# A change to a kernel

A Trainium2 kernel in Tile. Each change is traced through the code before it is run; then its result is given, and at the end why.

## The inputs

From the reference program:

~~~python
kernel_name = 'mk_xattn_ffn_d2_seqx_r4_1d46a8'
~~~

The reference program's inputs, by name, type and shape:

~~~text
x: float32 [2, 1024, 256]
ctx_1024: float32 [2, 77, 256]
fside_1x1xSxS2_0: float32 [1, 1, 1024, 77]
mask_BxSxS2_if1: int32 [2, 1024, 77]
L0_xattn_Wq: float32 [256, 256]
L0_xattn_Wk: float32 [256, 256]
L0_xattn_Wv: float32 [256, 256]
L0_xattn_Wo: float32 [256, 256]
L0_ffn_router_w: float32 [32, 256]
L0_ffn_router_bias: float32 [32]
L0_ffn_gate_w: float32 [32, 128, 256]
L0_ffn_up_w: float32 [32, 128, 256]
L0_ffn_down_w: float32 [32, 256, 128]
L0_ffn_sgate_w: float32 [512, 256]
L0_ffn_sup_w: float32 [512, 256]
L0_ffn_sdown_w: float32 [256, 512]
L1_xattn_Wq: float32 [256, 256]
L1_xattn_bq: float32 [256]
L1_xattn_Wk: float32 [256, 256]
L1_xattn_bk: float32 [256]
L1_xattn_Wv: float32 [256, 256]
L1_xattn_bv: float32 [256]
L1_xattn_Wo: float32 [256, 256]
L1_xattn_bo: float32 [256]
L1_ffn_gate_w: float32 [8, 256]
L1_ffn_gate_b: float32 [8]
L1_ffn_expert_bias: float32 [8]
L1_ffn_w1: float32 [8, 256, 1024]
L1_ffn_b1: float32 [8, 1024]
L1_ffn_w2: float32 [8, 1024, 256]
L1_ffn_b2: float32 [8, 256]
~~~

## The kernel

This version passes the check below. Parts that the changes do not touch are left out, as marked.

~~~python
from contextlib import ExitStack
import concourse.bass as bass
import concourse.bass_isa as bass_isa
import concourse.tile as tile
from concourse import mybir
from concourse.masks import make_identity
from concourse._compat import with_exitstack
F32 = mybir.dt.float32
I32 = mybir.dt.int32
BF16 = mybir.dt.bfloat16
F16 = mybir.dt.float16
AF = mybir.ActivationFunctionType
ALU = mybir.AluOpType
AX = mybir.AxisListType
PSUM = bass.MemoryType.PSUM
P = 128
D = 256
KC = D // P
B = 2
S = 1024
N = B * S
NT = N // P
# ... lines 23 to 26 left out
HG = 8
NG = H // HG
SK = 77
RW = HG * SK
NV = (RW + P - 1) // P
# ... lines 32 to 37 left out
VW = DH + 1
VSEG = [(0, 3, 0), (1, 3, 3 * VW), (3, 3, 6 * VW), (4, 3, 9 * VW), (6, 2, 12 * VW)]
VC = 14 * VW
RUNS = [(0, 4), (4, 4), (8, 4), (12, 4)]
NSD = 1
BT = 2
EPS = 1e-5
class Step:
    def __init__(self, eng, cost, need=(), acq=(), rel=(), ev=(), lat=0.0, wait=True):
        self.eng, self.cost, self.lat, self.wait = eng, cost, lat, wait
        self.need, self.acq, self.rel, self.ev = need, acq, rel, ev
def _on(eng):
# ... lines 50 to 55 stand in the diff
        self.bufs = {k: [0.0] * n for k, n in caps.items()}
        self.events, self.free, self.chains = {}, {}, []
    def add(self, prio, gen, after=0.0):
        self.chains.append([prio, gen, after, next(gen, None)])
    def start(self, c):
        st = c[3]
        t = max(c[2], self.free.get(st.eng, 0.0))
        for e in st.need:
            t = max(t, self.events.get(e, FAR))
        for b in st.acq:
            t = max(t, min(self.bufs[b], default=FAR))
        return t
    def run(self):
        while True:
# ... lines 70 to 84 stand in the diff
                self.bufs[b].remove(min(self.bufs[b]))
            c[3] = next(c[1], None)
            self.free[st.eng] = t + st.cost
            end = t + st.cost + st.lat + HOP
            for b in st.rel:
                self.bufs[b].append(end)
            for e in st.ev:
# ... lines 92 to 94 left out
def tile_xattn_ffn(ctx: ExitStack, tc: tile.TileContext, t_in, out):
    nc = tc.nc
    const = ctx.enter_context(tc.tile_pool(name="const", bufs=1))
    small = ctx.enter_context(tc.tile_pool(name="small", bufs=4))
# ... lines 99 to 103 left out
    ctxT = const.tile([P, KC, B, SK], F32, tag="ctx", name="ctx")
    def load_x(t0, t1):
        nc.sync.dma_start(x[:, t0:t1, :], t_in["x"][:, t0:t1, :])
# ... lines 107 to 123 left out
    vm = const.tile([P, B * NG, VC // VW], F32, tag="vm", name="vm")
    selv = const.tile([SK, NV, P], F16, tag="selv", name="selv")
# ... lines 126 to 134 left out
    def value_constants():
        yield POOL(0.8)
        vmask = const.tile([P, NV, HG], F32, tag="vmask", name="vmask")
        nc.gpsimd.memset(vmask, 1.0)
        nc.gpsimd.affine_select(
            out=vmask, in_=vmask, compare_op=ALU.is_ge, fill=0.0,
            base=0, pattern=[[P, NV], [-SK, HG]], channel_multiplier=1,
        )
        nc.gpsimd.affine_select(
            out=vmask, in_=vmask, compare_op=ALU.is_ge, fill=0.0,
            base=SK - 1, pattern=[[-P, NV], [SK, HG]], channel_multiplier=-1,
        )
        yield POOL(0.8)
        for j, (h0, nh, c0) in enumerate(VSEG):
            c = c0 // VW
            nc.gpsimd.tensor_copy(
                vm[:, :, c : c + nh], vmask[:, j, None, h0 : h0 + nh].to_broadcast([P, B * NG, nh])
            )
        yield DVE(0.5, ev=["selv"])
        sf = selv.rearrange("p j r -> p (j r)")
        nc.vector.memset(sf[:, RW:], 0.0)
        nc.vector.tensor_copy(
            sf[:, :RW].rearrange("p (h k) -> p h k", k=SK),
            ident[:SK, None, :SK].to_broadcast([SK, HG, SK]),
        )
    def other_constants(wk):
        def counted(dst, pattern, base, mult, nm):
            ii = wk.tile(dst.shape, I32, tag="cnt_" + nm, name=nm + "i", bufs=1)
            nc.gpsimd.iota(ii, pattern=pattern, base=base, channel_multiplier=mult)
            return dst, ii
        yield POOL(1.5)
# ... lines 166 to 173 left out
        yield POOL(0.6)
# ... lines 175 to 192 left out
    def load(shape, src, nm):
        d = const.tile(shape, F32, tag=nm, name=nm)
        nc.sync.dma_start(d, src)
        return d
    def ln_begin(t0, nt):
        d = dict(t0=t0, nt=nt)
        for nm, sh in (("st", [P, nt, 6]), ("mv", [P, nt, 2]), ("v", [P, nt]), ("r0", [P, nt]), ("q", [P, nt])):
            d[nm] = small.tile(sh, F32, tag=f"ln{nm}{nt}", name="ln" + nm)
        return d
    def ln_stats(d, i):
        nc.vector.bn_stats(d["st"][:, i, :], x[:, d["t0"] + i, :])
    def ln_aggr(d):
        for i in range(d["nt"]):
            nc.vector.bn_aggr(d["mv"][:, i, :], d["st"][:, i, :])
    def ln_var(d):
        nc.vector.tensor_scalar(d["v"], d["mv"][:, :, 1], EPS, None, ALU.add)
    def ln_root(d):
        nc.gpsimd.tensor_tensor(d["r0"], d["v"], nhalf[:, : d["nt"]], ALU.pow)
    def ln_newton(d, i, eng=None):
        r0, q, eng = d["r0"], d["q"], eng or nc.vector
        if i == 0:
            eng.tensor_tensor(q, r0, r0, ALU.mult)
        elif i == 1:
            eng.tensor_tensor(q, q, d["v"], ALU.mult)
        elif i == 2:
            eng.tensor_scalar(q, q, -0.5, 1.5, ALU.mult, ALU.add)
        else:
            eng.tensor_tensor(q, r0, q, ALU.mult)
    def ln_shift(d):
        nc.vector.scalar_tensor_tensor(d["r0"], d["mv"][:, :, 0], -1.0, d["q"], ALU.mult, ALU.mult)
    def ln_apply(d, i, dst, on_dve=False):
        if on_dve:
            nc.vector.tensor_scalar(
                dst, x[:, d["t0"] + i, :], d["mv"][:, i, 0:1], d["q"][:, i : i + 1],
# ... lines 227 to 229 left out
        nc.scalar.activation(
            dst, x[:, d["t0"] + i, :], AF.Identity,
            bias=d["r0"][:, i : i + 1], scale=d["q"][:, i : i + 1],
        )
    def rows_of(dst, t0, nt):
        return dst[t0 * P : (t0 + nt) * P, :].rearrange("(i p) d -> p i d", p=P)
    def pow2(bound, pool, nm, least):
        n = bound.shape[1]
        b = pool.tile([P, n], F32, tag=nm + "b", name=nm + "b")
        nc.vector.tensor_scalar(b, bound, least, None, ALU.max)
        e = pool.tile([P, n], I32, tag=nm + "e", name=nm + "e")
        nc.vector.tensor_scalar(e, b.bitcast(I32), 0x7F800000, None, ALU.bitwise_and)
        s = pool.tile([P, 2, n], F32, tag=nm + "s", name=nm + "s")
        nc.vector.tensor_scalar(
            s[:, 0, :].bitcast(I32), e, -1.0, float((127 + 127 + 14) << 23), ALU.mult, ALU.add
# ... lines 245 to 262 stand in the diff
        nc.sync.dma_start(v, vec.partition_broadcast(3))
        yield DVE(1.3)
        parts = []
        for i in range(3):
            p = pool.tile([3, D], BF16, tag=f"tr_p{i}", name=f"{nm}p{i}")
            nc.vector.tensor_copy(p, v)
            if i < 2:
                nc.vector.tensor_tensor(v, v, p, ALU.subtract)
            parts.append(p)
        yield POOL(0.2)
        r = o[nm] = const.tile([P, D], BF16, tag=nm, name=nm)
        nc.gpsimd.memset(r, 0.0)
        yield DVE(1.5)
        for i in range(3):
            nc.vector.scalar_tensor_tensor(
                r[:3], parts[i], rowsel[:3, i : i + 1], r[:3], ALU.mult, ALU.add
            )
    def attn_prep(l, o, ap, wk, ps, tag, w, maski=None):
        o["wq"], o["wo"] = w[:, 0], w[:, 3]
        if l == 1:
            yield DVE(0.7)
            o["mask"] = ap.tile([P, NT, SK], BF16, tag="negm", name="negm")
            nc.vector.tensor_scalar(o["mask"], maski, 0.0, -(2.0 ** 100), ALU.is_equal, ALU.mult)
        yield PE(4.0, acq=[tag])
        pk = ps.tile([P, NG, B * SK], F32, tag=tag, name="pk")
# ... lines 288 to 292 left out
                    start=(kc == 0), stop=(kc == KC - 1),
                )
        if l == 0:
            kT = pk
        else:
            yield ACT(0.7, rel=[tag])
            kT = wk.tile([P, NG, B * SK], F32, tag="kT", name="kT", bufs=1)
# ... lines 300 to 321 stand in the diff
        yield ACT(0.5, ev=["sq"])
        k16 = wk.tile([P, 2, NG, B * SK], F16, tag="k16", name="k16", bufs=1)
        nc.scalar.activation(k16[:, 0], kT, AF.Copy, scale=sk)
        yield DVE(0.4, rel=[tag] if l == 0 else [])
        nc.vector.scalar_tensor_tensor(k16[:, 1], kT, sk, k16[:, 0], ALU.mult, ALU.subtract)
        KS = ap.tile([KR, NP, 2, B * SK], F16, tag="KS", name=f"KS{l}")
        o["KS"] = KS
        for j0 in range(0, NP, 3):
            n = min(3, NP - j0)
            yield PE(0.13 * n, acq=[tag])
            pr = ps.tile([KR, 3, B * SK], F32, tag=tag, name="pr")
# ... lines 333 to 345 left out
    def attn_prep_v(l, o, ap, wk, ps, tag, w):
        yield PE(3.4, acq=[tag])
        pv = ps.tile([SK, B, D], F32, tag=tag, name="pv")
        for b in range(B):
            for kc in range(KC):
                nc.tensor.matmul(
                    pv[:, b], ctxT[:, kc, b, :], w[:, 2, kc, :], start=(kc == 0), stop=(kc == KC - 1)
                )
        yield DVE(0.6 if l == 0 else 1.2, rel=[tag] if l == 1 else [])
        if l == 0:
            v = pv
# ... lines 357 to 367 stand in the diff
        nc.scalar.activation(v16[:, 0], vf, AF.Copy, scale=sv[:SK])
        yield DVE(0.6, rel=[tag] if l == 0 else [])
        nc.vector.scalar_tensor_tensor(v16[:, 1], vf, sv[:SK], v16[:, 0], ALU.mult, ALU.subtract)
        yield POOL(1.0)
        VB = ap.tile([P, 2, B * NG, VC], F16, tag="VB", name=f"VB{l}")
        nq, nseg = B * NG, VC // VW
        vmf = vm.rearrange("p q h -> p (q h)")
# ... lines 375 to 378 left out
        for hl in range(2):
            for b in range(B):
                yield PE(0.5, acq=[tag], need=["selv"])
                pr = ps.tile([P, NG, nseg, DH], F32, tag=tag, name="pr")
                vq = v16[:, hl].rearrange("p (b g h d) -> p b g h d", b=B, g=NG, d=DH)
                for j, (h0, nh, c0) in enumerate(VSEG):
# ... lines 385 to 387 left out
                    )
                yield DVE(0.55, rel=[tag], ev=["VB"] if hl and b else [])
                c = slice(b * NG * nseg, (b + 1) * NG * nseg)
                nc.vector.tensor_tensor(
                    parts[hl][:, c, :DH], pr.rearrange("p g h d -> p (g h) d"),
                    vmf[:, c, None].to_broadcast([P, NG * nseg, DH]), ALU.mult,
# ... lines 394 to 400 stand in the diff
        BW = BT * P
        per = BT * NG
        QS, outs = {}, {}
        p16s = [work.tile([P, 2, NV * P], F16, tag=f"p16_{i}", name="p16", bufs=1) for i in range(3)]
        for p16 in p16s:
            nc.gpsimd.memset(p16[:, :, RW:], 0.0)
        turns = [0]
        def gathers(ms):
            first = True
            for m in ms:
                for k in range(TOPK):
                    for i in range(BT):
                        t = BT * m + i
                        yield POOL(
                            1.2, need=["yd"] if first else [],
                            ev=[("gx", m)] if (k, i) == (TOPK - 1, BT - 1) else [],
                        )
                        first = False
                        nc.gpsimd.indirect_dma_start(
                            x[:, t, :], None, yd,
                            bass.IndirectOffsetOnAxis(ap=sli[:, t, k : k + 1], axis=0),
                            compute_op=ALU.add,
# ... lines 423 to 434 stand in the diff
            ln_var(d)
            yield POOL(0.65)
            ln_root(d)
            yield DVE(0.95)
# ... lines 439 to 445 stand in the diff
            yield PE(0.43, acq=["mm"], rel=["lnh"])
            pt = ps_mm.tile([P, BT, KC, P], F32, tag="mm", name="pt")
            for i in range(BT):
                for kc in range(KC):
                    nc.tensor.transpose(pt[:, i, kc, :], h[:, i, kc * P : (kc + 1) * P], ident)
            yield ACT(0.48, acq=["hT"], rel=["mm"])
            hT = work.tile([P, BT, KC, P], F32, tag="hT", name="hT", bufs=2)
            nc.scalar.copy(hT, pt)
            yield PE(1.92, acq=["mm"], rel=["hT"])
            pq = ps_mm.tile([P, NG, BW], F32, tag="mm", name="pq")
            for g in range(NG):
                for kc in range(KC):
                    nc.tensor.matmul(
                        pq[:, g, :].rearrange("p (i c) -> p i c", i=BT),
                        op["wq"][:, kc, g * P : (g + 1) * P], hT[:, :, kc, :],
                        start=(kc == 0), stop=(kc == KC - 1 and l == 0),
                    )
                if l == 1:
                    nc.tensor.matmul(
                        pq[:, g, :], op["bq3"][:, g * P : (g + 1) * P], ones_b[:, :BW],
                        start=False, stop=True,
                    )
            yield ACT(0.57, need=["sq"], acq=["q16"])
            q16 = work.tile([P, 2, NG, BW], F16, tag="q16", name="q16", bufs=2)
            nc.scalar.activation(q16[:, 0], pq, AF.Copy, scale=op["sq"])
            yield DVE(0.66, rel=["mm"])
            nc.vector.scalar_tensor_tensor(q16[:, 1], pq, op["sq"], q16[:, 0], ALU.mult, ALU.subtract)
            c = slice(m * BW, (m + 1) * BW)
            yield SYNC(0.2, lat=2.4, rel=["q16"])
            for hl in range(2):
                nc.sync.dma_start(qd[hl, :, c].rearrange("(g p) c -> p g c", p=P), q16[:, hl])
            yield SYNC(0.2, lat=2.4, acq=["QS"], ev=[("QS", m)])
            q = QS[m] = work.tile([KR, NP, BW], F16, tag="QS", name="QS", bufs=2)
            for i, hl in enumerate((0, 0, 1)):
# ... lines 480 to 482 left out
        def unit(t, g):
            u = t * NG + g
            m = t // BT
            yield PE(
                0.51, need=["KS", ("QS", m)] + ([("sc", u - 1)] if u else []), acq=["sc"],
                ev=[("sc", u)], rel=["QS"] if u % per == per - 1 else [],
            )
            KS, q = op["KS"], QS[m]
            sc = ps_sc.tile([P, HG, P], F32, tag="sc", name="sc")
            c = slice((t % BT) * P, (t % BT + 1) * P)
            for i in range(2):
                for j in range(2):
                    pr = 4 * g + 2 * i + j
                    nc.tensor.matmul(
                        sc[:, 2 * (2 * i + j) : 2 * (2 * i + j) + 2, :SK], q[:, pr, c],
# ... lines 498 to 500 left out
                if l == 1:
                    nc.tensor.matmul(
                        sc[:, 4 * i : 4 * i + 4, :SK], ident_b,
                        op["mask"][:, t : t + 1, :].to_broadcast([P, HG // 2, SK]),
                        start=False, stop=True,
                    )
            sck = sc[:, :, :SK]
            mx = small.tile([P, HG], F32, tag="mx", name="mx", bufs=8)
            mxb = mx[:, :, None].to_broadcast([P, HG, SK])
            if l == 0:
                yield DVE(0.71, acq=["a"], rel=["sc"])
                a = work.tile([P, HG, SK], F32, tag="a", name="a", bufs=5)
                nc.vector.scalar_tensor_tensor(
                    a, sck, op["beta"], op["bias"][:, t % TPB, None, :].to_broadcast([P, HG, SK]),
# ... lines 515 to 517 left out
                nc.vector.tensor_reduce(mx, a, AX.X, ALU.max)
                yield POOL(1.31)
                nc.gpsimd.tensor_tensor(a, a, mxb, ALU.subtract)
            else:
                yield DVE(0.71)
                nc.vector.tensor_reduce(mx, sck, AX.X, ALU.max)
                yield DVE(0.71, acq=["a"], rel=["sc"])
                a = work.tile([P, HG, SK], F32, tag="a", name="a", bufs=5)
# ... lines 526 to 529 left out
            yield ACT(0.61, acq=["p16"])
            p16 = p16s[turns[0] % 3]
            turns[0] += 1
            nc.scalar.copy(p16[:, 0, :RW], af)
            yield POOL(1.31, rel=["a"])
            nc.gpsimd.tensor_tensor(p16[:, 1, :RW], af, p16[:, 0, :RW], ALU.subtract)
            yield SYNC(0.1, lat=2.6, acq=["pT"], rel=["p16"])
            pT = work.tile([P, 2 * NV, P], F16, tag="pT", name="pT", bufs=5)
            nc.sync.dma_start_transpose(pT, p16.rearrange("p a c -> p (a c)"))
            yield PE(0.37, need=["VB"], acq=["po"], rel=["pT"])
            qi = (t // TPB) * NG + g
            VB = op["VB"]
            po = ps_o.tile([P, HG, VW], F32, tag="po", name="po")
            pf = po.rearrange("p h d -> p (h d)")
            order = [(j, 0, 0) for j in (0, 2, 4, 1, 3)]
            order += [(j, a, b) for j in range(NV) for a, b in ((0, 1), (1, 0))]
            for n, (j, a, b) in enumerate(order):
                r = min(P, RW - j * P)
                h0, nh, c0 = VSEG[j]
                nc.tensor.matmul(
                    pf[:, h0 * VW : (h0 + nh) * VW], pT[:r, a * NV + j, :],
# ... lines 551 to 555 left out
            nc.vector.reciprocal(rs, po[:, :, DH])
            yield DVE(
                0.2, acq=["oN"] if g == 0 else [], need=[("o", u - 1)] if g else [],
                rel=["po"], ev=[("o", u)],
            )
            if g == 0:
                outs[t] = work.tile([P, D], F32, tag="oN", name="oN")
            nc.vector.tensor_tensor(
                outs[t][:, g * P : (g + 1) * P].rearrange("p (h d) -> p h d", d=DH),
                po[:, :, :DH], rs[:, :, None].to_broadcast([P, HG, DH]), ALU.mult,
            )
        def output(t):
            yield PE(0.22, need=[("o", t * NG + g) for g in range(NG)], acq=["mm"], rel=["oN"])
            o = outs.pop(t)
            pt = ps_mm.tile([P, KC, P], F32, tag="mm", name="pt")
            for kc in range(KC):
                nc.tensor.transpose(pt[:, kc, :], o[:, kc * P : (kc + 1) * P], ident)
            yield ACT(0.27, acq=["oT"], rel=["mm"])
            oT = work.tile([P, KC, P], F32, tag="oT", name="oT")
            nc.scalar.copy(oT, pt)
            yield PE(1.4, need=["wo"], acq=["mm"], rel=["oT"])
            pw = ps_mm.tile([P, D], F32, tag="mm", name="pw")
            for kc in range(KC):
                nc.tensor.matmul(
                    pw, oT[:, kc, :], op["wo"][:, kc, :], start=(kc == 0), stop=False
                )
            if l == 1:
                nc.tensor.matmul(pw, ones_b[:, :P], op["bo3"], start=False, stop=False)
            nc.tensor.matmul(pw, ident, x[:, t, :], start=False, stop=True)
            yield ACT(0.27, rel=["mm"], ev=[("x", t)])
            nc.scalar.copy(x[:, t, :], pw)
        ahead = 8
        if l == 1:
            plan.add(-20, gathers(range(NT // BT)))
        for m in range(NT // BT):
            plan.add(per * m - ahead, block(m))
        for t in range(NT):
            for g in range(NG):
                plan.add(t * NG + g, unit(t, g))
            plan.add(t * NG + 3, output(t))
    def rank(k, g, t0, nt, work, ps, tag):
        ne, kk, mask = k["ne"], k["kk"], k["mask"]
        mk = mask[:, t0 : t0 + nt, :]
        yield PE(0.3, acq=[tag], need=["consts"] + ([("ms", g - 1)] if g else []))
        R = ps.tile([P, nt, ne], F32, tag="mm", name="R")
        mms = [(0, ustr, mk)]
# ... lines 602 to 608 left out
        for n, (t, a, b) in enumerate(mms):
            nc.tensor.matmul(R[:, t:, :], a, b, start=(n == 0), stop=(n == len(mms) - 1))
        big = 0.17 if kk > 1 else 0.1
        yield DVE(big, ev=[("ms", g)])
        with nc.allow_low_precision(reason="integers up to 16"):
            nc.vector.tensor_reduce(
                k["msum"][:, g, :], mk.rearrange("p t e -> p e t"), AX.X, ALU.add
            )
        yield DVE(big, rel=[tag])
        Vm = k["Vm"][:, t0 : t0 + nt, :]
        nc.vector.scalar_tensor_tensor(Vm, R, 1.0, mk, ALU.add, ALU.mult)
        yield DVE(1.1 if kk > 1 else 0.15)
        m = work.tile([P, nt, 8], F32, tag=f"mr{ne}", name="mr", bufs=2)
        if kk > 1:
            V = work.tile([P, nt, ne], F32, tag=f"Vr{ne}", name="Vr", bufs=2)
            nc.vector.tensor_tensor(V, mk, ebase[:, None, :].to_broadcast([P, nt, ne]), ALU.mult)
# ... lines 625 to 627 left out
        else:
            nc.vector.tensor_reduce(m[:, :, 0:1], Vm, AX.X, ALU.add)
        yield DVE(0.5, ev=[("pf", g)])
# ... lines 631 to 636 left out
    def places(k, g, t0, nt):
# ... lines 638 to 641 left out
        yield DVE(size, need=[("pf", g), "consts"])
# ... lines 643 to 645 left out
        yield DVE(size, ev=[("oa", g)], rel=["route"])
# ... lines 647 to 652 left out
    def slots(k, ng, work, ps, tag):
        ne, kk, ns, mask = k["ne"], k["kk"], k["ns"], k["mask"]
        yield PE(0.3, acq=[tag])
        cnt = ps.tile([ne, P], F32, tag="mm", name="cnt")
# ... lines 657 to 660 left out
        yield DVE(0.7, rel=[tag])
# ... lines 662 to 666 left out
        yield PE(0.3, acq=[tag])
        po = ps.tile([P, 2, ne], F32, tag="mm", name="po")
        nc.tensor.matmul(po, cb, uu[:ne, :, :ne], start=True, stop=True)
        yield DVE(0.15, rel=[tag])
        off = work.tile([P, 2, ne], F32, tag=f"off{ne}", name="off", bufs=1)
        nc.vector.tensor_copy(off, po)
# ... lines 673 to 682 left out
        nc.vector.tensor_reduce(es_, ce, AX.X, ALU.add)
        nc.vector.tensor_tensor(Vm, V, Vm, ALU.add)
        nc.vector.tensor_scalar(es_, es_, float(ne - 1), None, ALU.min)
        yield PE(0.3, acq=[tag], ev=["pe"], wait=False)
        pe = ps.tile([1, P], F32, tag="mm", name="pe")
# ... lines 688 to 693 left out
        if kk == 1:
            nc.vector.tensor_reduce(m[:, :, 0:1], Vm, AX.X, ALU.add)
# ... lines 696 to 701 left out
        yield DVE(0.2, need=["pe"], rel=[tag], wait=False)
        nc.vector.tensor_copy(k["ei"], pe)
        parts = [
            (g, i, min(8, nt * kk)) for g, (_, nt) in enumerate(RUNS) for i in range(0, nt * kk, 8)
        ]
        for q, (g, i0, n) in enumerate(parts):
            yield DVE(ns * n * 0.00055, acq=["ob"])
            ob = k["pool"].tile([P, 2, D], F32, tag="lnh", name="ob", bufs=2)
# ... lines 710 to 717 left out
            yield PE(0.06 * n, need=[("oa", g)], acq=[] if q else [tag], rel=["ob"], wait=last)
            if q == 0:
                mp = ps.tile([P, ns], F32, tag="mm", name="mp")
# ... lines 721 to 725 left out
        yield DVE(0.4, rel=[tag])
        nc.vector.tensor_copy(k["tok"], mp)
        nc.vector.tensor_scalar(k["gi"], k["tok"], -1.0, 0.0, ALU.add, ALU.max)
    def slot_tiles(pool, ne, kk, ns):
        k = dict(ne=ne, kk=kk, ns=ns, pf={}, pool=pool)
# ... lines 731 to 737 left out
        k["oa"] = [
            pool.tile([P, P, nt * kk], F16, tag=f"oa{ne}_{g}", name="oa")
            for g, (_, nt) in enumerate(RUNS)
        ]
        return k
    def shared_weights(o, wk, wsh, wr):
        m = pers.tile([P, 2, 4], F32, tag="wsm", name="wsm")
        for i in range(3):
            yield DVE(1.1)
            nc.vector.tensor_reduce(
                m[:, 0, i : i + 1], wsh[:, i, :], AX.X, ALU.max, apply_absolute_value=True
            )
# ... lines 750 to 756 stand in the diff
        nc.vector.tensor_scalar(il, inv, 2.0 ** -11, None, ALU.mult)
        gu = pers.tile([P, 1], F32, tag="wgu", name="wgu")
        nc.vector.tensor_scalar(gu, m[:, 1, 0:1], m[:, 1, 1:2], 65536.0, ALU.mult, ALU.mult)
        sh, ih = pow2(gu, pers, "shs", 2.0 ** -60)
        o["ig"] = il[:, 0:1]
        o["cu"] = pers.tile([P, 1], F32, tag="wcu", name="wcu")
# ... lines 763 to 766 left out
        yield DVE(0.3, ev=["wr"])
# ... lines 768 to 771 left out
        nc.vector.tensor_scalar(rf[0], wr, sc[:, 3:4], None, ALU.mult)
        nc.vector.scalar_tensor_tensor(rf[1], wr, sc[:, 3:4], rf[0], ALU.mult, ALU.subtract)
        for i in range(3):
            for c in (slice(0, 512), slice(512, 1024)):
                yield ACT(0.6)
                nc.scalar.activation(wsh[:, i, c], wsh[:, i, c], AF.Copy, scale=sc[:, i : i + 1])
                yield ACT(0.5)
                nc.scalar.copy(w16[:, 0, i, c], wsh[:, i, c])
                yield POOL(1.1)
                nc.gpsimd.tensor_tensor(
                    w16[:, 1, i, c], wsh[:, i, c], w16[:, 0, i, c], ALU.subtract
                )
    HL = ((0, 0), (0, 1), (1, 0))
    def turned(h, ps):
        pt = ps.tile([P, 2, D], F32, tag="mm", name="pt")
        for a in range(2):
            for kc in range(KC):
                nc.tensor.transpose(
# ... lines 790 to 798 stand in the diff
        ln_var(d)
        yield POOL(0.97)
        ln_root(d)
        yield DVE(0.95)
# ... lines 803 to 812 stand in the diff
            for a in range(2):
                ln_apply(d, i + a, h[:, a, :], late)
            yield SYNC(0.1, wait=False)
            nc.sync.dma_start(rows_of(hd[:, :D], t0 + i, 2), h)
            yield PE(0.43, acq=[tag], rel=["rlnh"])
            pt = turned(h, ps)
            yield ACT(0.57)
            hi = hT[:, i : i + 2, 0].rearrange("p i c n -> p i (c n)")
            nc.scalar.activation(hi, pt, AF.Copy, scale=2.0 ** 11)
            yield DVE(0.66, rel=[tag])
            nc.vector.scalar_tensor_tensor(
                hT[:, i : i + 2, 1].rearrange("p i c n -> p i (c n)"), pt, 2.0 ** 11, hi,
                ALU.mult, ALU.subtract,
            )
        yield PE(0.7, need=["wr"], acq=[tag])
        pl = ps.tile([P, nt, E0], F32, tag="mm", name="pl")
        for i in range(nt):
            for n, (a, b) in enumerate(HL):
                for kc in range(KC):
                    nc.tensor.matmul(
                        pl[:, i, :], hT[:, i, a, kc, :], o["wr"][:, b, kc, :],
# ... lines 834 to 837 left out
        yield DVE(0.6, rel=[tag])
# ... lines 839 to 843 left out
        nc.vector.tensor_reduce(m, s, AX.X, ALU.max)
# ... lines 845 to 849 left out
        nc.vector.tensor_reduce(sm, s, AX.X, ALU.add)
        nc.vector.reciprocal(sm, sm)
        p = sc[:, ts, :E0]
# ... lines 853 to 855 left out
        for i in range(nt):
            nc.vector.max(mx[:, i, :], sc[:, t0 + i, :E0])
# ... lines 858 to 860 left out
        for i in range(nt):
            nc.vector.match_replace(left[:, i, :], m8[:, t0 + i, :], sc[:, t0 + i, :], -8.0)
        nc.vector.tensor_scalar(mask[:, ts, :], left[:, :, :E0], -7.0, None, ALU.is_lt)
    def gates0(k, t0, nt):
# ... lines 865 to 867 left out
        nc.vector.tensor_reduce(sm, k["m8"][:, ts, :4], AX.X, ALU.add)
        nc.vector.tensor_scalar(sm, sm, 1e-12, None, ALU.max)
        nc.vector.reciprocal(sm, sm)
        nc.vector.tensor_tensor(
            k["G"][:, ts, :], k["sc"][:, ts, :E0], sm[:, :, None].to_broadcast([P, nt, E0]), ALU.mult
# ... lines 873 to 876 left out
    def shared_products(o, hT, i, c, dst):
        for q, (a, b) in enumerate(HL):
            for kc in range(KC):
                nc.tensor.matmul(
                    dst.rearrange("p (t n) -> p t n", t=4),
                    o["w"][:, b, i, kc * HS0 + c * P : kc * HS0 + (c + 1) * P],
                    hT[:, :, a, kc, :],
                    start=(q == 0 and kc == 0), stop=(q == 2 and kc == KC - 1),
                )
    def shared_gate(o, hT, sg, ps, tag, nm):
        for c in range(0, NHC, 2):
            yield PE(2.56, acq=[tag])
            pg = ps.tile([P, 2, 512], F32, tag=tag, name="pg")
            for a in range(2):
                shared_products(o, hT, 0, c + a, pg[:, a, :])
            yield ACT(1.0, rel=[tag], ev=[nm] if c + 2 == NHC else [])
            nc.scalar.activation(sg[:, c : c + 2, :], pg, AF.Silu, scale=o["ig"])
    def shared_rest(o, hT, sg, wk, ps, tag, bank, done, nm=None):
        w16 = o["w"]
        for c in range(NHC):
            if sg is None:
                yield PE(1.28, acq=[bank])
                pg = ps.tile([P, 512], F32, tag=tag, name="pg")
                shared_products(o, hT, 0, c, pg)
# ... lines 901 to 905 left out
            yield PE(1.28, acq=[bank] if c else [bank, "h16"], need=[nm] if nm else [])
            pu = ps.tile([P, 512], F32, tag=tag, name="pu")
            shared_products(o, hT, 1, c, pu)
# ... lines 909 to 916 left out
        for i in range(0, 4, 2):
            yield PE(2.6, acq=[bank], rel=["h16"] if i else [])
            py = ps.tile([P, 2, D], F32, tag=tag, name="py")
            for a in range(2):
                for q, (u, v) in enumerate(HL):
# ... lines 922 to 927 left out
            yield from done(i, py)
    def experts0(k, w0, es, hook):
        work = es.enter_context(tc.tile_pool(name="f0s", bufs=3))
# ... lines 931 to 933 left out
        ps_o = es.enter_context(tc.tile_pool(name="f0_o", bufs=2, space=PSUM))
        st = {}
        def take(s):
# ... lines 937 to 940 left out
            st[s] = dict(h=hs)
        def turn(s):
# ... lines 943 to 945 left out
            hT = work.tile([P, KC, P], F32, tag="hsT", name="hsT")
            nc.vector.tensor_copy(hT, pt)
            st[s]["hT"] = hT
        def up(s):
            e = regs[s]
            pu = ps_u.tile([P, 2, F0], F32, tag="pu", name="pu")
            for kc in range(KC):
                nc.tensor.matmul(
                    pu, st[s]["hT"][:, kc, :], w0[:, bass.ds(e, 1), kc * D : (kc + 1) * D],
# ... lines 955 to 967 left out
        def down(s):
            e = regs[s]
            po = ps_o.tile([P, D], F32, tag="po", name="po")
            nc.tensor.matmul(
                po, st[s]["heT"], w0[:, bass.ds(e, 1), 2 * D : 3 * D], start=True, stop=True
# ... lines 973 to 975 left out
            nc.scalar.activation(y, po, AF.Copy, scale=gate)
# ... lines 977 to 993 left out
        for s in range(NS0 + 2):
# ... lines 995 to 999 left out
                turn(s + 1)
            if s < NS0:
                up(s)
            hook(s)
            if 0 <= s - 1 < NS0:
                mid(s - 1)
# ... lines 1006 to 1013 stand in the diff
        for i in range(0, nt, 2):
            yield (DVE if late else ACT)(0.65 if late else 0.99, acq=["rlnh"])
            h = work.tile([P, 2, D], F32, tag="lnh", name="lnh", bufs=2)
            for a in range(2):
                ln_apply(d, i + a, h[:, a, :], late)
            yield SYNC(0.1, wait=False)
            nc.sync.dma_start(rows_of(hx[:, :D], t0 + i, 2), h)
            yield PE(0.43, acq=[tag], rel=["rlnh"])
            pt = turned(h, ps)
            yield ACT(0.48, rel=[tag])
            nc.scalar.copy(hT[:, i : i + 2, :], pt)
        yield PE(0.22 * nt * KC, acq=[tag])
        pl = ps.tile([P, nt, E1], F32, tag="mm", name="pl")
        for i in range(nt):
            for kc in range(KC):
                nc.tensor.matmul(
                    pl[:, i, :], hT[:, i, kc * P : (kc + 1) * P], wr1[:, kc, :],
# ... lines 1031 to 1033 left out
        yield DVE(0.9, rel=[tag])
# ... lines 1035 to 1038 left out
        nc.vector.tensor_reduce(m, s, AX.X, ALU.max)
# ... lines 1040 to 1043 left out
        nc.vector.tensor_reduce(cm, s, AX.X, ALU.max)
# ... lines 1045 to 1047 left out
    def experts1(k, es):
        wp = es.enter_context(tc.tile_pool(name="f1w", bufs=3))
        work = es.enter_context(tc.tile_pool(name="f1s", bufs=2))
        ps_t = es.enter_context(tc.tile_pool(name="f1_t", bufs=2, space=PSUM))
        ps_h = es.enter_context(tc.tile_pool(name="f1_h", bufs=4, space=PSUM))
        ps_o = es.enter_context(tc.tile_pool(name="f1_o", bufs=2, space=PSUM))
# ... lines 1054 to 1059 left out
        def weights(s):
            w = wp.tile([P, 2 * 2048 + nf], F32, tag="w1", name="w1")
            b2 = wp.tile([P, D], F32, tag="b2", name="b2")
            nc.sync.dma_start(w, t_in["w_exp1"][:, bass.ds(ev[s], 1), :])
            nc.sync.dma_start(b2, t_in["b2"][bass.ds(ev[s], 1), :].partition_broadcast(P))
# ... lines 1065 to 1071 left out
        def turn(s):
# ... lines 1073 to 1076 left out
            hT = work.tile([P, KC, P], F32, tag="hsT", name="hsT")
            nc.vector.tensor_copy(hT, pt)
            xb = work.tile([P, D], F32, tag="xb", name="xb")
            nc.gpsimd.tensor_tensor(xb, u["h"][:, D:], u["b2"], ALU.add)
            u.update(xb=xb, hT=hT)
        def up(s):
            u = st[s]
            w, hT = u["w"], u["hT"]
            h1 = work.tile([P, nf, P], F32, tag="h1", name="h1")
            for f in range(nf):
                ph = ps_h.tile([P, P], F32, tag="ph", name="ph")
                for kc in range(KC):
                    nc.tensor.matmul(
                        ph, w[:, kc * F1 + f * P : kc * F1 + (f + 1) * P], hT[:, kc, :],
# ... lines 1091 to 1098 left out
        def down(s):
            u = st.pop(s)
            po = ps_o.tile([P, D], F32, tag="po", name="po")
            for f in range(nf):
                nc.tensor.matmul(
                    po, u["h1"][:, f, :], u["w"][:, 2048 + f * D : 2048 + (f + 1) * D],
# ... lines 1105 to 1107 left out
            nc.vector.tensor_tensor(y, po, u["xb"], ALU.add)
# ... lines 1109 to 1144 left out
    def chain(*gens):
        for g in gens:
            yield from g
# ... lines 1148 to 1151 left out
    dp = es_d.enter_context(tc.tile_pool(name="dsp", bufs=1))
    k0 = slot_tiles(dp, E0, TOPK, NS0)
    k0["sc"] = dp.tile([P, NT, E0 + 4], F32, tag="sc", name="sc")
    k0["m8"] = dp.tile([P, NT, 8], F32, tag="m8r", name="m8r")
    for i in range(4):
        nc.gpsimd.memset(k0["sc"][:, :, E0 + i : E0 + i + 1], -2.0 - i)
# ... lines 1158 to 1164 left out
    with ExitStack() as es:
# ... lines 1166 to 1168 left out
        wl = lambda q, c: q.dma_start(w[:, c], t_in["attn_w0"][:, c])
        load_x(0, BT)
        wl(nc.scalar, 1)
        nc.scalar.dma_start(ctxT, t_in["ctxT"])
        wl(nc.sync, 0)
        wl(nc.scalar, 2)
        load_x(BT, 2 * BT)
        fside = ap.tile([P, TPB, SK], F32, tag="fside", name="fside")
        nc.scalar.dma_start(fside, t_in["fside"])
        load_x(2 * BT, 4 * BT)
        wl(nc.scalar, 3)
        load_x(4 * BT, NT)
        sw = k0["sw"] = {}
        wsh = ap.tile([P, 3, 1024], F32, tag="wsh", name="wsh")
        nc.sync.dma_start(wsh, t_in["w_shared"])
        wr0 = ap.tile([P, KC * E0], F32, tag="wr0", name="wr0")
        nc.sync.dma_start(wr0, t_in["w_router"].rearrange("p c e -> p (c e)"))
        sw["rb"] = load([P, E0], t_in["router_bias"].partition_broadcast(P), "rb0")
        bq = load([P, NG], t_in["bqr"], "bq")
        bk = load([P, NG], t_in["bkr"], "bk")
        bv = load([P, D], t_in["bv"].partition_broadcast(P), "bv")
        wr1 = load([P, KC, E1], t_in["w_gate1"], "wr1")
        gb1 = load([P, E1], t_in["gate_b"].partition_broadcast(P), "gb1")
        eb1 = load([P, E1], t_in["expert_bias"].partition_broadcast(P), "eb1")
        op0 = dict(bias=fside)
        plan = Plan(ATT_BUFS)
        for m in range(NT // BT):
            plan.events["xin", m] = 3.0 + 1.5 * m
        plan.add(-30, attn_prep(0, op0, ap, ap, pools[1], "mm", w), 6.0)
        plan.add(-25, value_constants())
        plan.add(-25, attn_prep_v(0, op0, ap, ap, pools[1], "mm", w), 8.0)
# ... lines 1200 to 1206 stand in the diff
                route0(k0, t0, nt, hTs(t0, nt), dp, pools[4], "r", False),
                rank(k0, g, t0, nt, dp, pools[4], "r"), gates0(k0, t0, nt),
            ))
            plan.add(8 * g + 11, places(k0, g, t0, nt))
        plan.run()
    w0p = es_w.enter_context(tc.tile_pool(name="f0w", bufs=1, side="right"))
    w0 = w0p.tile([P, E0, 3 * D], F32, tag="w0", name="w0")
    for q in range(8):
        nc.scalar.dma_start(w0[:, 4 * q : 4 * q + 4, :], t_in["w_exp0"][:, 4 * q : 4 * q + 4, :])
    with ExitStack() as es:
        wk = es.enter_context(tc.tile_pool(name="sh", bufs=1))
        ps = es.enter_context(tc.tile_pool(name="d_mm", bufs=3, space=PSUM))
# ... lines 1219 to 1224 left out
        plan = Plan(dict(mm=3, s=4, ob=2, ssg=2, h16=1, route=1, rlnh=2))
        for t in range(NT):
            plan.events["x", t] = 0.0
        for g in range(len(RUNS) - 1):
            plan.events["oa", g] = 0.0
        plan.events["wr"] = 0.0
        g = len(RUNS) - 1
        t0, nt = RUNS[g]
        for e in ("consts", ("ms", g - 1)):
            plan.events[e] = 0.0
        plan.add(0, chain(
            route0(k0, t0, nt, hTs(t0, nt), dp, ps, "mm", True),
            rank(k0, g, t0, nt, dp, ps, "mm"), slots(k0, len(RUNS), wk, ps, "mm"),
        ))
        plan.add(1, places(k0, g, t0, nt))
        plan.add(2, gates0(k0, t0, nt), 20.0)
        plan.add(3, shared_rest(k0["sw"], hTs(0, 4), None, wk, pss, "s", "s", add_x))
        plan.run()
    es_d.close()
    with ExitStack() as es:
        ap = es.enter_context(tc.tile_pool(name="at1c", bufs=1))
        w = ap.tile([P, 4, KC, D], F32, tag="w_att", name="w_att1")
        with ExitStack() as e2:
            wk = e2.enter_context(tc.tile_pool(name="ap1", bufs=1))
            ps = e2.enter_context(tc.tile_pool(name="ap1_ps", bufs=1, space=PSUM))
            maski = wk.tile([P, NT, SK], I32, tag="maski", name="maski")
            prep = chain(
                attn_prep(1, op1, ap, wk, ps, "mm", w, maski),
                attn_prep_v(1, op1, ap, wk, ps, "mm", w),
            )
            def hook1(s):
                if s == 4:
                    nc.sync.dma_start(w, t_in["attn_w1"])
                    nc.sync.dma_start(maski, t_in["mask"])
# ... lines 1259 to 1262 left out
        dp = es_w.enter_context(tc.tile_pool(name="f1d", bufs=1, side="right"))
        k1 = slot_tiles(dp, E1, 1, NS1)
        with ExitStack() as e2:
            wk = e2.enter_context(tc.tile_pool(name="sh1", bufs=1))
# ... lines 1267 to 1278 left out
            plan = Plan(dict(ATT_BUFS, ysh=3, h16=1))
            for e in ("KS", "VB", "sq", "wo", "consts"):
                plan.events[e] = 0.0
            plan.events["yd"] = 3.0
            attention(1, op1, k0["sli"], pools, plan, add_y)
            for n in range(1, NB):
                o, hT = k0["sw"], hTs(4 * n, 4)
                plan.add(-40 + n, shared_gate(o, hT, sg[n - 1], pools[2], "sc", ("sg", n)))
                plan.add(
                    8 * n - 14,
                    shared_rest(o, hT, sg[n - 1], wk, pools[4], "mm", "r", keep_y(n), ("sg", n)),
                )
            for g, (t0, nt) in enumerate(RUNS[:-1]):
                plan.add(8 * g + 10, chain(
# ... lines 1293 to 1295 left out
            plan.run()
    with ExitStack() as e2:
        ps = e2.enter_context(tc.tile_pool(name="g_mm", bufs=4, space=PSUM))
        g = len(RUNS) - 1
        t0, nt = RUNS[g]
        plan = Plan(dict(mm=4, ob=2, route=1, rlnh=2))
        for e in ["consts", ("ms", g - 1)] + [("x", t) for t in range(NT)] + [("oa", i) for i in range(g)]:
            plan.events[e] = 0.0
        plan.add(0, chain(
            route1(k1, t0, nt, dp, ps, "mm", True), rank(k1, g, t0, nt, dp, ps, "mm"),
            slots(k1, len(RUNS), dp, ps, "mm"),
        ))
        plan.add(1, places(k1, g, t0, nt))
        plan.run()
    with ExitStack() as es:
        for _ in experts1(k1, es):
            pass
    es_w.close()
def _layout(i):
    import numpy as np
    i = {k: np.asarray(v) for k, v in i.items()}
    def rows(a):
        c = a.shape[0] // P
        return a.reshape(c, P, -1).transpose(1, 0, 2)
    a = {}
    a["x"] = rows(i["x"].reshape(N, D))
    ct = i["ctx_1024"].reshape(B * SK, D).T
    a["ctxT"] = rows(ct).reshape(P, KC, B, SK)
    for l in range(2):
        ws = [rows(i[f"L{l}_xattn_W{c}"].T) for c in "qkvo"]
        a[f"attn_w{l}"] = np.stack(ws, axis=1)
    a["fside"] = rows(i["fside_1x1xSxS2_0"].reshape(S, SK))
    a["w_shared"] = np.stack(
        [rows(i[f"L0_ffn_{c}_w"].T).reshape(P, 1024) for c in ("sgate", "sup", "sdown")], axis=1
    )
    a["w_router"] = rows(i["L0_ffn_router_w"].T)
# ... lines 1332 to 1338 left out
    a["mask"] = rows(i["mask_BxSxS2_if1"].reshape(N, SK))
# ... lines 1340 to 1342 left out
    a["bq"] = i["L1_xattn_bq"]
    a["bo"] = i["L1_xattn_bo"]
    a["w_gate1"] = rows(i["L1_ffn_gate_w"].T)
# ... lines 1346 to 1353 left out
def kernel(**inputs):
    import concourse.bacc as _bacc
    import concourse.tile as _tile
    from concourse import mybir as _mybir
    from concourse.bass_utils import run_bass_kernel_spmd as _run
    nc = _bacc.Bacc("TRN2", target_bir_lowering=False, num_devices=1)
    arrays, t_in = {}, {}
    for name, a in _layout(inputs).items():
        arrays[f"in_{name}_dram"] = a
        t_in[name] = nc.dram_tensor(
            f"in_{name}_dram", a.shape, _mybir.dt.from_np(a.dtype), kind="ExternalInput"
        ).ap()
    out = nc.dram_tensor("out_0_dram", (N, D), F32, kind="ExternalOutput").ap()
    with _tile.TileContext(nc) as tc:
        tile_xattn_ffn(tc, t_in, out)
    r = _run(nc, [arrays], core_ids=[0])
    return r.results[0]["out_0_dram"].reshape(B, S, D)
~~~

## The check

Each version is built for the chip and then run in the instruction-level simulator with its race detector on. The run must end, and the outputs must be finite and agree with the reference within bounds. A version can fail by a data race, a semaphore race, a deadlock, NaN or inf, wrong values, a read of memory that it has not written, or a refusal by the build. The simulator fills memory that was never written with NaN and refuses most reads of bytes that still belong to an earlier tile. Tile gives a tile its slot at its first write; tiles of one tag take their slots in the order in which the code first writes them, while other ready work may be reordered; a deadlock over slots is found when the kernel is built.

## Change 1, to the kernel above

~~~diff
--- before.py
+++ after.py
@@ -50,6 +50,7 @@
     return lambda cost, **k: Step(eng, cost, **k)
 PE, ACT, DVE, POOL, SYNC = (_on(e) for e in ("pe", "act", "dve", "pool", "sync"))
 HOP = 0.15
+SLACK = 0.2
 FAR = 1e9
 class Plan:
     def __init__(self, caps):
@@ -70,15 +71,18 @@
             self.chains = [c for c in self.chains if c[3] is not None]
             if not self.chains:
                 return max(self.free.values())
+            starts = [(self.start(c), c[0], n) for n, c in enumerate(self.chains)]
+            first = {}
+            for t, _, n in starts:
+                e = self.chains[n][3].eng
+                first[e] = min(t, first.get(e, FAR))
             best = {}
-            for n, c in enumerate(self.chains):
-                t = self.start(c)
-                e = c[3].eng
-                t0 = self.free.get(e, 0.0)
-                key = (t, c[0], n)
-                if e not in best or key < best[e][0]:
-                    best[e] = (key, c)
-            (t, _, _), c = min(best.values(), key=lambda b: b[0])
+            for t, prio, n in starts:
+                e = self.chains[n][3].eng
+                if t <= first[e] + SLACK:
+                    best[e] = min(best.get(e, (FAR, 0, 0.0)), (prio, n, t))
+            t, n = min((b[2], b[1]) for b in best.values())
+            c = self.chains[n]
             assert t < FAR, [(c[0], c[3].eng, c[3].need, c[3].acq) for c in self.chains]
             st = c[3]
             for b in st.acq:
@@ -245,18 +249,13 @@
         )
         nc.vector.tensor_scalar(s[:, 1, :].bitcast(I32), e, -float(14 << 23), None, ALU.add)
         return s[:, 0, :], s[:, 1, :]
-    def greatest(src, rows, pool, nm, n=1):
-        m = pool.tile([P, 2, n], F32, tag=nm + "m", name=nm + "m")
+    def greatest(src, rows, dst):
         if rows < P:
-            nc.vector.memset(m[:, 0, :], 0.0)
+            nc.vector.memset(dst, 0.0)
         nc.vector.tensor_reduce(
-            m[:rows, 0, :], src, AX.XY if len(src.shape) == 3 and n == 1 else AX.X, ALU.max,
+            dst[:rows], src, AX.XY if len(src.shape) == 3 else AX.X, ALU.max,
             apply_absolute_value=True,
         )
-        return m
-    def everywhere(m):
-        nc.gpsimd.partition_all_reduce(m[:, 1, :], m[:, 0, :], P, bass_isa.ReduceOp.absmax)
-        return m[:, 1, :]
     def three_rows(vec, pool, nm, o):
         yield SYNC(0.1, lat=3.0)
         v = pool.tile([3, D], F32, tag="tr_v", name=nm + "v")
@@ -300,22 +299,21 @@
             for g in range(NG):
                 nc.scalar.activation(kT[:, g], pk[:, g], AF.Identity, bias=bk[:, g : g + 1])
         yield DVE(1.3)
-        mq = greatest(w[:, 0], P, ap, "qb")
-        mk = greatest(kT, P, ap, "kb")
+        m = ap.tile([P, 2, 3], F32, tag="qkm", name="qkm")
+        for i, src in enumerate((w[:, 0], kT) if l == 0 else (w[:, 0], kT, bq)):
+            greatest(src, P, m[:, 0, i : i + 1])
+        yield POOL(0.5)
+        n = 2 + l
+        nc.gpsimd.partition_all_reduce(m[:, 1, :n], m[:, 0, :n], P, bass_isa.ReduceOp.absmax)
+        yield DVE(1.1)
         if l == 1:
-            mb = greatest(bq, P, ap, "bb")
-        yield POOL(1.0)
-        qb, kb = everywhere(mq), everywhere(mk)
-        if l == 1:
-            bb = everywhere(mb)
-        yield DVE(1.5)
-        qs = ap.tile([P, 1], F32, tag="qbs", name="qbs")
-        if l == 1:
-            nc.vector.scalar_tensor_tensor(qs, qb, 256.0, bb, ALU.mult, ALU.add)
+            nc.vector.scalar_tensor_tensor(
+                m[:, 1, 0:1], m[:, 1, 0:1], 256.0, m[:, 1, 2:3], ALU.mult, ALU.add
+            )
         else:
-            nc.vector.tensor_scalar(qs, qb, 256.0, None, ALU.mult)
-        sk, ik = pow2(kb, ap, "sk", 2.0 ** -15)
-        o["sq"], iq = pow2(qs, ap, "sq", 2.0 ** -15)
+            nc.vector.tensor_scalar(m[:, 1, 0:1], m[:, 1, 0:1], 256.0, None, ALU.mult)
+        to, back = pow2(m[:, 1, :2], ap, "sqk", 2.0 ** -15)
+        o["sq"], sk, iq, ik = to[:, 0:1], to[:, 1:2], back[:, 0:1], back[:, 1:2]
         beta = ap.tile([P, 1], F32, tag="beta", name="beta")
         nc.vector.tensor_scalar(beta, iq, ik, DH ** -0.5, ALU.mult, ALU.mult)
         o["beta"] = beta
@@ -357,11 +355,12 @@
         else:
             v = wk.tile([SK, B, D], F32, tag="v", name="v", bufs=1)
             nc.vector.tensor_tensor(v, pv, bv[:SK, None, :].to_broadcast([SK, B, D]), ALU.add)
-        mv = greatest(v, SK, ap, "vb")
+        m = ap.tile([P, 2], F32, tag="vm", name="vmx")
+        greatest(v, SK, m[:, 0:1])
         yield POOL(0.5)
-        vb = everywhere(mv)
+        nc.gpsimd.partition_all_reduce(m[:, 1:2], m[:, 0:1], P, bass_isa.ReduceOp.absmax)
         yield DVE(0.8)
-        sv, iv = pow2(vb, ap, "sv", 2.0 ** -60)
+        sv, iv = pow2(m[:, 1:2], ap, "sv", 2.0 ** -60)
         yield ACT(0.6)
         v16 = wk.tile([SK, 2, B * D], F16, tag="v16", name="v16", bufs=1)
         vf = v.rearrange("p b d -> p (b d)")
@@ -394,7 +393,7 @@
                 )
         yield ACT(0.6, ev=["wo"])
         nc.scalar.activation(w[:, 3], w[:, 3], AF.Copy, scale=iv)
-    ATT_BUFS = dict(mm=2, sc=2, po=1, r=1, a=5, p16=3, pT=5, lnh=2, hT=2, q16=2, QS=2, oN=3, oT=3, route=2, rlnh=2)
+    ATT_BUFS = dict(mm=2, sc=2, po=1, r=1, a=5, p16=3, pT=5, lnh=2, hT=2, q16=2, QS=2, oN=3, oT=3, route=2, rlnh=2, ln=4)
     def attention(l, op, sli, pools, plan, add_y=None):
         work, ps_mm, ps_sc, ps_o, ps_r = pools
         qd = dram.tile([2, D, N], F16, tag=f"qd{l}", name=f"qd{l}")
@@ -423,12 +422,18 @@
                         )
         def block(m):
             t0 = BT * m
-            d = ln_begin(t0, BT)
             for i in range(BT):
                 if l == 1 and t0 >= 4:
-                    yield DVE(0.34, need=[("gx", m), ("y", t0 // 4)])
+                    yield DVE(
+                        0.34, need=[("gx", m), ("y", t0 // 4)], acq=[] if i else ["ln"]
+                    )
                     add_y(t0 + i)
-                yield DVE(0.34, need=[("gx", m)] if l == 1 else [("xin", m)])
+                yield DVE(
+                    0.34, need=[("gx", m)] if l == 1 else [("xin", m)],
+                    acq=[] if i or (l == 1 and t0 >= 4) else ["ln"],
+                )
+                if i == 0:
+                    d = ln_begin(t0, BT)
                 ln_stats(d, i)
             yield DVE(0.35)
             ln_aggr(d)
@@ -439,7 +444,7 @@
             for i in range(4):
                 ln_newton(d, i)
             ln_shift(d)
-            yield ACT(0.99, acq=["lnh"])
+            yield ACT(0.99, acq=["lnh"], rel=["ln"])
             h = work.tile([P, BT, D], F32, tag="lnh", name="lnh", bufs=2)
             for i in range(BT):
                 ln_apply(d, i, h[:, i, :])
@@ -750,7 +755,7 @@
         yield DVE(0.15)
         nc.vector.tensor_reduce(m[:, 0, 3:4], wr, AX.X, ALU.max, apply_absolute_value=True)
         yield POOL(0.5)
-        everywhere(m)
+        nc.gpsimd.partition_all_reduce(m[:, 1, :], m[:, 0, :], P, bass_isa.ReduceOp.absmax)
         yield DVE(2.0)
         sc, inv = pow2(m[:, 1, :], pers, "wss", 2.0 ** -60)
         il = pers.tile([P, 4], F32, tag="wil", name="wil")
@@ -790,9 +795,11 @@
                     pt[:, a, kc * P : (kc + 1) * P], h[:, a, kc * P : (kc + 1) * P], ident
                 )
         return pt
-    def ln_steps(d):
-        for i in range(d["nt"]):
-            yield DVE(0.34, need=[("x", d["t0"] + i)], acq=[] if i else ["route"])
+    def ln_steps(t0, nt):
+        for i in range(nt):
+            yield DVE(0.34, need=[("x", t0 + i)], acq=[] if i else ["route"])
+            if i == 0:
+                d = ln_begin(t0, nt)
             ln_stats(d, i)
         yield DVE(0.55)
         ln_aggr(d)
@@ -803,10 +810,10 @@
         for i in range(4):
             ln_newton(d, i)
         ln_shift(d)
+        return d
     def route0(k, t0, nt, hT, work, ps, tag, late):
         o, sc, G, m8, mask = k["sw"], k["sc"], k["G"], k["m8"], k["mask"]
-        d = ln_begin(t0, nt)
-        yield from ln_steps(d)
+        d = yield from ln_steps(t0, nt)
         for i in range(0, nt, 2):
             yield (DVE if late else ACT)(0.65 if late else 0.99, acq=["rlnh"])
             h = work.tile([P, 2, D], F32, tag="lnh", name="lnh", bufs=2)
@@ -1006,8 +1013,7 @@
             if 0 <= s - 2 < NS0:
                 down(s - 2)
     def route1(k, t0, nt, work, ps, tag, late):
-        d = ln_begin(t0, nt)
-        yield from ln_steps(d)
+        d = yield from ln_steps(t0, nt)
         yield SYNC(0.1, wait=False)
         nc.sync.dma_start(rows_of(hx[:, D:], t0, nt), x[:, t0 : t0 + nt, :])
         hT = work.tile([P, nt, D], F32, tag="hTr", name="hTr", bufs=2)
@@ -1200,7 +1206,7 @@
         plan.add(0, other_constants(ap))
         plan.add(4, shared_weights(sw, ap, wsh, wr0), 19.0)
         op1 = {}
-        plan.add(20, chain(three_rows(t_in["bq"], ap, "bq3", op1), three_rows(t_in["bo"], ap, "bo3", op1)))
+        plan.add(20, chain(three_rows(t_in["bq"], ap, "bq3", op1), three_rows(t_in["bo"], ap, "bo3", op1)), 30.0)
         attention(0, op0, None, pools, plan)
         for g, (t0, nt) in enumerate(RUNS[:-1]):
             plan.add(8 * g + 10, chain(
~~~

### Trace

1. The hunks in order.
- `SLACK = 0.2`: a Python constant.
- `Plan.run`: per engine, the lowest priority number among chains that can start within `SLACK` of the earliest. This changes the order in which instructions are traced.
- `greatest` writes into a given `dst`; `everywhere` is removed.
- `attn_prep`: one tile `m` [P,2,3], tag `qkm`; one `partition_all_reduce`; one `pow2` with n=2, tags `sqkb`, `sqke`, `sqks`.
- `attn_prep_v`: tile `m` [P,2], tag `vm`, pool `ap`.
- `ATT_BUFS`: token `ln=4`.
- `block`: `ln_begin` moves behind the first DVE step; `ln` is acquired there and released at the `lnh` step.
- `shared_weights`: `everywhere(m)` is inlined.
- `ln_steps`, `route0`, `route1`: `ln_begin` moves inside, and `d` is returned.
- `three_rows` chain: `after=30.0`.

2. The selection code. Engine e has `first[e]` as its earliest start. With `first[e] = 5.0`, a chain at 5.0 with priority 12 and a chain at 5.15 with priority 3, the second wins, at t = 5.15. The default `(FAR, 0, 0.0)` loses to any real priority. Can a blocked chain be chosen? A chain with a missing event or an empty token list has t = `FAR`. It passes `t <= first[e] + SLACK` only when every chain of that engine is blocked, and then `min((b[2], b[1]) ...)` takes another engine. `need` and `acq` therefore still gate every step.

3. `greatest` in `attn_prep`. `w[:, 0]` is [128,2,256] and `kT` is [128,NG,154]. Both have three dims, so `AX.XY` reduces them into `m[:, 0, 0:1]` and `m[:, 0, 1:2]`. `bq` is [128,NG] with two dims, so `AX.X` reduces it into `m[:, 0, 2:3]` at l = 1. The dropped `n == 1` test held in all removed calls, which used the default. At l = 0 `kT = pk` is PSUM, read by VectorE as its single PSUM input.

4. Does the all-reduce read an unwritten column? `n = 2 + l`. At l = 0 it reads `m[:, 0, :2]`, both columns written, and column 2 is never touched. At l = 1 it reads three columns, all written. The GpSimd operands are in SBUF and contiguous within a row. The inlined call in `shared_weights` has the same operands as before, four columns wide, with column 3 written by `tensor_reduce(m[:, 0, 3:4], wr, ...)`.

5. The scale arithmetic. Column 0 of `m[:, 1]` becomes 256·qb at l = 0, or 256·qb + bb at l = 1, written in place element on element. All operands start at partition 0. Column 1 stays kb. `pow2(m[:, 1, :2], ...)` gives `to` and `back` of shape [128,2]. `o["sq"] = to[:, 0:1]`, `sk = to[:, 1:2]`, `iq = back[:, 0:1]` and `ik = back[:, 1:2]` match the old pairs, with the same floor `2.0 ** -15`. The offsets inside `s` are 0, 4, 8 and 12 bytes, fp32-aligned [P,1] operands. `beta` takes two fp32 pointer scalars' worth of the same values.

6. Does tag `vm` collide with the mask tile `vm`? The mask is `const.tile(..., tag="vm")` and lives through both layers. The new tile is `ap.tile([P, 2], F32, tag="vm", name="vmx")`. Slots belong to a pool, and `ap` is a different pool: `at1c` at l = 1, while the l = 0 pool is opened in lines left out, inside a `with ExitStack()` block after `const`. The Python name is `m`, so `vmf = vm.rearrange(...)` still refers to the mask. One `vmx` tile is made per `ap` pool, so one slot suffices.

7. Partitions of `vmx`. `rows = SK = 77 < 128`, so `memset(dst, 0.0)` covers all 128 partitions of column 0, and the reduce then overwrites partitions 0 to 76. The all-reduce reads column 0 fully written and writes column 1, which `pow2` reads. Both writes are on VectorE to one tile, a dependency that Tile tracks.

8. `ln` tokens. `small` has `bufs=4`; tags `lnst2` to `lnq2` serve `block`, and the count 4 equals `ln=4`. Run l = 0: block 0, i = 0 acquires, i = 1 has `acq=[]`, and the ACT step releases. Blocks 0 to 3 can be open together, and block 4 needs a release. Run l = 1: blocks 0 and 1 (t0 = 0, 2) acquire at the statistics step. Blocks 2 to 7 (t0 = 4 to 14) acquire at the `add_y` step with i = 0 and not again. One acquire and one release per block, 8 of each per plan.

9. When does a release become visible? `run` removes the token, calls `next(c[1], None)`, which traces the step's instructions, and only then appends to `rel`. So the `ln_apply` reads of block 0, the last readers of `r0` and `q`, are traced before block 4 calls `ln_begin` and writes `st`. The fifth tile of a tag waits only on earlier-traced instructions.

10. Can the held token stall the plan at l = 1? Blocks 2 and up take `ln` only once `("gx", m)` and `("y", t0 // 4)` exist, and the same events cover i = 1. Blocks 0 and 1 need only `("gx", m)`. After that a block needs `lnh`, which the next PE step of its holder releases given `mm`. Holders of `mm` printed in `block` and `output` release it one or two steps on. The step holding `pq` needs `q16`, released by the first SYNC step with no acquire. `QS` is an exposed token: two later blocks holding both would starve unit 0. Priorities `per * m - ahead` rise with m, and `SLACK` tilts near-ties toward the lower m, so this inversion gets rarer. The actual order is not computed by hand.

11. Route tiles. Tags `ln...4` have 4 slots, and each plan runs at most three route chains under `route=2` or `route=1`. `d` is created at i = 0 before `ln_stats(d, 0)` and returned through `yield from`. `chain` ignores return values and wraps only the outer generators.

12. Order without events. `attn_prep` reads `w`, `ctxT` and `bq`, whose DMAs are traced before the plan at l = 0. Units need `KS` and `VB`, the q16 step needs `sq`, and `output` needs `wo`. `vm` is written by the second step of `value_constants`, which starts near time 0; `attn_prep_v` starts at 8.0 or later. `other_constants` starts near 0 and writes constants in lines left out. `rowsel` is read by `three_rows`, now later, at 30.0. `bq3` and `bo3` are read only at l = 1, after `plan.run()` has emptied all chains. A shift of 0.2 does not cross these gaps. The `mx` tag has 8 slots and no token; its span at l = 0 lies inside `a=5`, and at l = 1 inside `sc=2` plus `a=5`, which is 7.

13. Weighing. The rewritten maxima write every byte they read and yield the same scales. The riskiest new access is the GpSimd read of `vmx` column 0 on partitions 77 to 127, closed by `nc.vector.memset(dst, 0.0)`, with the tag question closed by `ap.tile`. The open risk is a slot deadlock from the new trace order, possible only and bounded by `ln=4`. The version is expected to pass.

Verdict before the run: it passes the check (chance of passing: 77 in 100).

### Result

The version passed the check.

## Why change 1 passed

A near version deadlocked:

~~~text
DeadlockException: Deadlock detected!
Tile lnmv_5733 (needed by I-6204, InstBNStatsAggregate from kernel.py::210) is waiting for a slot of tag 'lnmv2' of pool 'small' (bufs=4); all of that tag's slots are held by lnmv_5713, lnmv_5718, lnmv_5723, lnmv_5728.
Tile pu_6216 (needed by I-6217, InstMatmult from kernel.py::879) is waiting for a slot of tag 'mm' of pool 'at1_r' (bufs=1); all of that tag's slots are held by pu_6187.
If the tiles on a line above must be live at the same time, raise bufs= for their tag or give some of them another tag.
  line 1366, in kernel: with _tile.TileContext(nc) as tc:
~~~

From that version to this one (the hunks that bear on the fault; 3 others are left out):

~~~diff
--- before.py
+++ after.py
@@ -394,5 +394,5 @@
         yield ACT(0.6, ev=["wo"])
         nc.scalar.activation(w[:, 3], w[:, 3], AF.Copy, scale=iv)
-    ATT_BUFS = dict(mm=2, sc=2, po=1, r=1, a=5, p16=3, pT=5, lnh=2, hT=2, q16=2, QS=2, oN=3, oT=3, route=2, rlnh=2)
+    ATT_BUFS = dict(mm=2, sc=2, po=1, r=1, a=5, p16=3, pT=5, lnh=2, hT=2, q16=2, QS=2, oN=3, oT=3, route=2, rlnh=2, ln=4)
     def attention(l, op, sli, pools, plan, add_y=None):
         work, ps_mm, ps_sc, ps_o, ps_r = pools
@@ -423,10 +423,16 @@
         def block(m):
             t0 = BT * m
-            d = ln_begin(t0, BT)
             for i in range(BT):
                 if l == 1 and t0 >= 4:
-                    yield DVE(0.34, need=[("gx", m), ("y", t0 // 4)])
+                    yield DVE(
+                        0.34, need=[("gx", m), ("y", t0 // 4)], acq=[] if i else ["ln"]
+                    )
                     add_y(t0 + i)
-                yield DVE(0.34, need=[("gx", m)] if l == 1 else [("xin", m)])
+                yield DVE(
+                    0.34, need=[("gx", m)] if l == 1 else [("xin", m)],
+                    acq=[] if i or (l == 1 and t0 >= 4) else ["ln"],
+                )
+                if i == 0:
+                    d = ln_begin(t0, BT)
                 ln_stats(d, i)
             yield DVE(0.35)
@@ -439,5 +445,5 @@
                 ln_newton(d, i)
             ln_shift(d)
-            yield ACT(0.99, acq=["lnh"])
+            yield ACT(0.99, acq=["lnh"], rel=["ln"])
             h = work.tile([P, BT, D], F32, tag="lnh", name="lnh", bufs=2)
             for i in range(BT):
~~~

The weak place is the trace order under `SLACK`. `small` has `bufs=4`, so each tag of `ln_begin(t0, BT)` has four slots, while `attention` adds 8 `block` chains. The near version has the same selection rule but no `ln` token.

Its message shows the result: `lnmv_5733`, needed by I-6204, the `bn_aggr` in `ln_aggr`, waits for tag `lnmv2` while four tiles hold all four slots. A slot of `mv` frees only after `ln_shift`, also on VectorE. The message names `at1_r`, likely layer 1, and a second waiter, `pu_6216`. It does not print the cycle.

The rule comes from the code and the message: no more tiles of a tag may be live than its `bufs`. `ln=4` enforces it. A block takes `ln` at its first DVE step and returns it at `ACT(0.99, acq=["lnh"], rel=["ln"])`. `run` traces that step's `ln_apply` calls before it appends to `rel`, so a fifth block's `bn_stats` and `bn_aggr` follow every reader of a finished block's tiles.

Moving `ln_begin` alone likely changes nothing, since Tile gives a slot at the first write (not run). The original kernel had no token either. Its strict earliest-start order likely kept a fifth block from opening that early; no printed line bounds it.

On a chip. No chip run of this version is shown, and a pass in the simulator leaves that open.

The trace in hindsight. Steps 8 and 9 decided it: 8 blocks, one acquire and one release each, `ln=4` against `bufs=4`, release after tracing. Step 5 is false in "two fp32 pointer scalars' worth": `iq` is the tensor input, `ik` the one pointer scalar, `DH ** -0.5` an immediate. Step 13 ranked the `vmx` read as riskiest; the near run points to the `ln` slots. The result settles, for this build, the `QS` stall and the slot deadlock left open in steps 10 and 13. Step 10's "gets rarer" was a guess. Step 6 (the layer 0 pool), step 11 (the layer 1 route chains) and step 12 (`mx` readers, constants) rested on left-out lines.

To carry over. When a change alters how a plan interleaves generator chains, list each pool tag that several chains share. Check that a token no larger than its `bufs` is taken before the first write and returned after the last reader is traced.
